# A change to a kernel

A Trainium2 kernel in raw Bass. Each change is traced through the code before it is run; then its result is given, and at the end why.

## The inputs

From the reference program:

~~~python
kernel_name = 'mk_xattn_ffn_d4_seqx_r8_6f6f52'
~~~

The reference program's inputs, by name, type and shape:

~~~text
x: float32 [4, 256, 256]
ctx_2048: float32 [4, 256, 256]
mask_BxSx4224_bf0: bool [4, 256, 528]
L0_xattn_Wq: float32 [256, 256]
L0_xattn_Wk: float32 [64, 256]
L0_xattn_Wv: float32 [64, 256]
L0_xattn_Wfc: float32 [256, 256]
L0_xattn_bfc: float32 [256]
L0_ffn_gate_w: float32 [256, 8]
L0_ffn_w1: float32 [8, 256, 128]
L0_ffn_b1: float32 [8, 128]
L0_ffn_w2: float32 [8, 128, 256]
L0_ffn_b2: float32 [8, 256]
L0_ffn_shared_w1: float32 [256, 256]
L0_ffn_shared_b1: float32 [256]
L0_ffn_shared_w2: float32 [256, 256]
L0_ffn_shared_b2: float32 [256]
L1_xattn_wq: float32 [256, 256]
L1_xattn_wk: float32 [256, 256]
L1_xattn_wv: float32 [256, 256]
L1_xattn_wo: float32 [256, 256]
L1_ffn_w1: float32 [1024, 256]
L1_ffn_w2: float32 [256, 1024]
L2_xattn_Wq: float32 [256, 256]
L2_xattn_Wk: float32 [256, 256]
L2_xattn_Wv: float32 [256, 256]
L2_ffn_W_fc: float32 [1024, 256]
L2_ffn_W_proj: float32 [256, 1024]
L3_xattn_Wq: float32 [256, 256]
L3_xattn_bq: float32 [256]
L3_xattn_Wkv: float32 [256, 512]
L3_xattn_bkv: float32 [512]
L3_xattn_Wp: float32 [256, 256]
L3_xattn_bp: float32 [256]
L3_ffn_router_w: float32 [256, 8]
L3_ffn_w1: float32 [8, 256, 1024]
L3_ffn_w2: float32 [8, 512, 256]
L3_ffn_w_gate: float32 [256, 1024]
L3_ffn_w_up: float32 [256, 1024]
L3_ffn_w_down: float32 [1024, 256]
~~~

## The kernel

This version passes the check below. Parts that the changes do not touch are left out, as marked.

~~~python
from contextlib import ExitStack
import numpy as np
import concourse.bass as bass
from concourse import mybir
F32 = mybir.dt.float32
BF16 = mybir.dt.bfloat16
U8, U16 = mybir.dt.uint8, mybir.dt.uint16
U32 = mybir.dt.uint32
I32 = mybir.dt.int32
ACT = mybir.ActivationFunctionType
ALU = mybir.AluOpType
AX = mybir.AxisListType
P = 128
BATCH, SEQ, D = 4, 256, 256
TOK = BATCH * SEQ
NT = TOK // P
NC = D // P
HALF = TOK // 2
# ... lines 19 to 21 left out
class Core:
    def __init__(self, nc, ctx):
        self.nc, self.ctx, self.serial, self.used, self.old = nc, ctx, 0, [], []
        self.X = self.sb(ctx, "X", [P, NT, D], F32)
        self.XN = self.sb(ctx, "XN", [P, NT, D], F32)
        self.XT = self.sb(ctx, "XT", [P, NC, TOK], F32)
# ... lines 28 to 30 left out
        self.W = [self.sb(ctx, "W0", [P, 5632], F32)[:, :], both[:, NC * TOK:NC * TOK + 5632]]
# ... lines 32 to 35 left out
        self.magic = self.sb(ctx, "magic", [P, 2], F32)
        self.ST = self.sb(ctx, "ln_st", [P, NT, 6], F32)
        self.PS = ctx.enter_context(nc.psum_tensor("PS", [P, 8, 512], F32))
# ... lines 39 to 44 stand in the diff
    def sem(self, name):
        self.serial += 1
        handle = self.nc.alloc_semaphore(f"{name}_{self.serial}")
        self.used.append(handle)
        return handle
# ... lines 50 to 59 left out
    def bank(self, b):
        return self.PS[:, b, :]
# ... lines 62 to 65 left out
        self.eng, self.sem, self.n = eng, sem, 0
# ... lines 67 to 70 left out
def setup(core, dram):
    nc = core.nc
    zeroed, made, iota_done = (core.sem(n) for n in ("zeroed", "made", "iota_done"))
    loaded = [core.sem(f"loaded{i}") for i in range(4)]
    with ExitStack() as ctx:
        iota_i = core.sb(ctx, "iota_i", [P, 8], I32)
        with nc.Block() as block:
            @block.sync
            def _(sp):
                for i in range(4):
                    sp.dma_start(core.X[:, 2 * i:2 * i + 2, :], dram["x"][2 * i * P:2 * (i + 1) * P, :].rearrange(
                        "(t p) d -> p t d", p=P)).then_inc(loaded[i], 16)
# ... lines 83 to 90 left out
            def _(dve):
# ... lines 92 to 98 left out
                for t in range(NT):
                    dve.wait_ge(loaded[t // 2], 16)
# ... lines 101 to 104 left out
def project_tokens(pe, core, src, Wm, C, first_bank, tiles):
    for t in tiles:
        b, o = first_bank + t // 2, (t % 2) * D
        for c in range(NC):
# ... lines 109 to 120 stand in the diff
        SD = core.sb(ctx, "ln_sd", [P, NT], F32)
        RS = core.sb(ctx, "ln_rs", [P, NT], F32)
        SH = core.sb(ctx, "ln_sh", [P, NT], F32)
        def features(half, c):
            return core.XT[:, c, half * HALF:(half + 1) * HALF], core.bank(2 * half + c)
# ... lines 126 to 135 stand in the diff
                    pool.sem_clear(handle)
            @block.tensor
            def _(pe):
                if ahead is not None:
                    project_tokens(pe, core, core.CT, ahead, ahead.shape[2], 4, range(0, NT))
                if ahead_features is not None:
                    for th in range(2):
                        project_features(pe, core, core.CT, ahead_features, 0, th, 4 + th)
# ... lines 144 to 152 left out
                if ahead_features is not None:
                    for th in range(2):
                        project_features(pe, core, core.CT, ahead_features, 1, th, 6 + th)
            @block.scalar
            def _(act):
                for half in range(2):
                    T = slice(HN * half, HN * half + HN)
                    act.wait_ge(aggr, HN * (half + 1))
                    act.activation(SD[:, T], MV[:, T, 1], ACT.Sqrt, bias=core.ln_eps[:, 0:1]).then_inc(std, 1)
                    act.wait_ge(shift, half + 1)
# ... lines 163 to 165 left out
                for half in range(2):
                    dst, src = features(half, 0)
# ... lines 168 to 170 left out
            def _(dve):
                for half in range(2):
                    T = slice(HN * half, HN * half + HN)
                    for t in range(HN * half, HN * half + HN):
                        dve.bn_aggr(MV[:, t, :], core.ST[:, t, :]).then_inc(aggr, 1)
                    dve.wait_ge(std, half + 1)
                    dve.reciprocal(RS[:, T], SD[:, T]).then_inc(rstd, 1)
                    dve.wait_ge(rstd, half + 1)
                    dve.scalar_tensor_tensor(out=SH[:, T], in0=MV[:, T, 0], scalar=-1.0, in1=RS[:, T],
                                             op0=ALU.mult, op1=ALU.mult).then_inc(shift, 1)
# ... lines 181 to 183 left out
                for half in range(2):
                    dst, src = features(half, 1)
# ... lines 186 to 188 left out
def out_project(core, Wo, bias_dram):
    nc = core.nc
    start, transposed, evacuated, projected, loaded, biased, added = (core.sem(n) for n in (
        "start", "transposed", "evacuated", "projected", "loaded", "biased", "added"))
    with ExitStack() as ctx:
        BB = core.sb(ctx, "bias_all", [P, D], F32)
        with nc.Block() as block:
            @block.sync
            def _(sp):
                sp.dma_start(BB[:, :], bias_dram.partition_broadcast(P)).then_inc(loaded, 16)
# ... lines 199 to 218 left out
            def _(act):
                act.preload_act_table_set("sqrt_and_others")
                for half in range(2):
                    act.wait_ge(transposed, 2 * half + 1)
                    act.activation(core.XT[:, 0, half * HALF:(half + 1) * HALF], core.bank(2 * half),
                                   ACT.Copy).then_inc(evacuated, 1)
            @block.vector
            def _(dve):
                for half in range(2):
                    dve.wait_ge(transposed, 2 * half + 2)
                    dve.tensor_copy(core.XT[:, 1, half * HALF:(half + 1) * HALF],
                                    core.bank(2 * half + 1)).then_inc(start, 1)
                dve.wait_ge(loaded, 16)
# ... lines 232 to 246 left out
def attention_l0(core, Wq, Wk, Wv, VE, q8, k8, ones_dram, scale, prefetch):
# ... lines 248 to 251 left out
    units = [("k", 0, KD, th) for th in range(2)] + [("q", c, P, th) for c in range(NC) for th in range(2)]
    NU = len(units)
# ... lines 254 to 257 left out
    shared = []
# ... lines 259 to 284 left out
    with ExitStack() as ctx:
# ... lines 286 to 294 left out
        E = core.sb(ctx, "E", [P, ERING, PER, SEQ], F32)
# ... lines 296 to 301 left out
        with nc.Block() as block:
            @block.sync
            def _(sp):
# ... lines 305 to 346 left out
                for n in range(HALVES):
                    load_max(n)
                    g = n // 2
                    if n % 2 and g >= 1:
                        if g + RING - 1 < GROUPS:
                            load(g + RING - 1)
                        for dst, src in prefetch[g - 1::GROUPS - 1]:
                            sp.dma_start(dst, src).then_inc(prefetched, 16)
                sp.wait_ge(prefetched, 16 * len(prefetch))
            @block.tensor
            def _(pe):
                def wait_shared(event):
                    n = place_of[event]
                    if n >= 3:
                        kind, i = shared[n - 3]
                        pe.wait_ge({"max": maxed, "turn_max": max_out, "turn": normed}[kind], i + 1)
# ... lines 363 to 399 left out
                for u, (name, oc, m, th) in enumerate(units):
                    Wm, src = (Wk, core.CT) if name == "k" else (Wq, core.XT)
# ... lines 402 to 468 left out
            def _(act):
                def copy_max(n):
# ... lines 471 to 474 left out
                    act.activation(MT[:, h, :], core.bank_bf16(shared_bank(("turn_max", n)))[0:PARTS * PER, 0:HALF],
                                   ACT.Copy).then_inc(max_out, 1)
                def take_sum(s):
# ... lines 478 to 481 left out
                    act.activation(OS[:, g % 2, b * SEQ:(b + 1) * SEQ], core.PS[:, 4, 0:SEQ],
                                   ACT.Copy).then_inc(summed, 1)
                for n in range(NU + 1):
                    if n < NU:
                        m = units[n][2]
                        act.wait_ge(projected, n + 1)
                        act.activation(part(n, 0), core.PS[0:m, n, :], ACT.Copy).then_inc(high, 1)
                    if n >= 1:
                        u, m = n - 1, units[n - 1][2]
                        act.wait_ge(rest, u + 1)
                        act.activation(part(u, 1), R[0:m, u, :], ACT.Copy).then_inc(middle, 1)
# ... lines 493 to 545 left out
        ins = pe.matmul(core.bank(bank), Wm[:, c, oc * P:(oc + 1) * P], src[:, c, th * HALF:(th + 1) * HALF],
                        start=(c == 0), stop=(c == NC - 1))
    return ins
def attention_l2(core, Wq, Wv, q8, k8, block_mean, zeros, eps, scale, ffn_weights):
# ... lines 550 to 555 left out
    units = [(name, oc, th) for oc in range(NC) for name in ("k", "q") for th in range(2)]
    NU = len(units)
# ... lines 558 to 571 left out
    with ExitStack() as ctx:
# ... lines 573 to 581 left out
        E = core.sb(ctx, "E", [P, ERING, PER, SEQ], F32)
# ... lines 583 to 598 left out
        SC = core.sb(ctx, "group_scale", [P, 32], BF16)
        with nc.Block() as block:
            @block.sync
            def _(sp):
                def store(T, dst, oc, i, last, stored):
                    sp.wait_ge((high, middle, low)[i], last + 1)
                    sp.dma_start(dst[32 * oc:32 * oc + 32, i], T[:, oc, i, :]).then_inc(stored, 16)
# ... lines 606 to 645 left out
            def _(pe):
# ... lines 647 to 672 left out
                for th in range(2):
                    project_features(pe, core, core.XT, Wq, 0, th, th).then_inc(q_projected, 1)
# ... lines 675 to 680 left out
                for th in range(2):
                    project_features(pe, core, core.XT, Wq, 1, th, 4 + th).then_inc(q_projected, 1)
# ... lines 683 to 714 left out
            def _(pool):
# ... lines 716 to 722 left out
                def cast_weights(i):
                    if i == 0:
                        for stored in stored_k0:
# ... lines 726 to 731 stand in the diff
                def sign_weights(i):
                    pool.wait_ge(below, 4 * (i + 1))
                    pool.tensor_tensor(ABOVE, ABOVE, BELOW, ALU.subtract).then_inc(signed, 1)
                    if i:
                        pool.wait_ge(w_turned, 16 * i)
                def weight_signs(i):
                    pool.wait_ge(signed, i + 1)
                    pool.tensor_tensor(by_group(QW), by_group(ABOVE), SC[:, :].unsqueeze(2).to_broadcast([P, 32, GROUP]),
# ... lines 740 to 762 left out
            def _(act):
# ... lines 764 to 772 left out
                for u in range(NU):
# ... lines 774 to 776 left out
                    act.activation(SD[:, u % 2, :], core.bank(mean_bank(u)), ACT.Ln, bias=EP[:, 0:1]).then_inc(logged, 1)
# ... lines 778 to 790 left out
            def _(dve):
# ... lines 792 to 828 left out
                def quantise_weights(i, m):
# ... lines 830 to 835 left out
                    elif m == 4:
# ... lines 837 to 839 left out
                        dve.tensor_scalar(SC[:, :], GS[:, :], 1.0 / GROUP, 1e-8, ALU.mult, ALU.max).then_inc(scaled_w, 1)
# ... lines 841 to 870 left out
def moe_gelu(core, ctx, W1, W2, B1, B2, GW):
    nc = core.nc
    E, EX = 8, 10
    logits, taken, vmax, diff, ex, gated, turned, turned_out, up, acted, down, added, biased, completed = (core.sem(n) for n in (
        "logits", "taken", "vmax", "diff", "ex", "gated", "turned", "turned_out", "up", "acted", "down", "added",
        "biased", "completed"))
    units = [(e, th) for e in range(EX) for th in range(2)]
    NU = len(units)
# ... lines 879 to 886 left out
    H = core.sb(ctx, "hidden", [P, 2, HALF], F32)
    with nc.Block() as block:
        @block.tensor
        def _(pe):
            def go_down(u):
                e, th = units[u]
                pe.wait_ge(acted, u + 1)
                if u == 1:
                    pe.wait_ge(taken, 1)
                if u >= 2:
                    pe.wait_ge(added, 4 * (u - 1))
                for j in range(4):
                    ins = pe.matmul(core.PS[:, 4 + 2 * (u % 2) + j // 2, (j % 2) * D:(j % 2 + 1) * D],
                                    H[:, u % 2, j * P:(j + 1) * P], W2[:, e, :], start=True, stop=True)
                ins.then_inc(down, 1)
# ... lines 902 to 927 left out
        def _(act):
            act.wait_ge(diff, 1)
            act.activation(EG[:, :], DF[:, :], ACT.Exp).then_inc(ex, 1)
            for u, (e, th) in enumerate(units):
                act.wait_ge(up, u + 1)
                if u >= 2:
                    act.wait_ge(down, u - 1)
                act.activation(H[:, u % 2, :], core.bank(u % 4), ACT.Gelu, bias=B1[:, e:e + 1]).then_inc(acted, 1)
# ... lines 936 to 940 left out
        def _(dve):
# ... lines 942 to 965 left out
            for u, (e, th) in enumerate(units):
                dve.wait_ge(down, u + 1)
# ... lines 968 to 983 left out
def route(core, ctx, GW, slots, bank):
    nc = core.nc
    E, BLOCKS = 8, slots // P
# ... lines 987 to 998 left out
    BEFORE = core.sb(ctx, "before", [P, P], F32)
# ... lines 1000 to 1010 left out
    def pool_part(pool):
# ... lines 1012 to 1016 left out
        pool.iota(BI[:, :], pattern=[[1, BLOCKS]], base=0, channel_multiplier=0).then_inc(made, 1)
# ... lines 1018 to 1061 left out
    def dve_place(dve):
# ... lines 1063 to 1072 left out
        chain(dve.tensor_tensor(AT[:, :, :], core.PS[:, bank, 0:NT * E].rearrange("p (t e) -> p t e", e=E),
# ... lines 1074 to 1084 left out
def moe_silu(core, ctx, W1, WGU, WD, GW, xs, ys, out):
    nc = core.nc
    HID, HC = 512, 4
# ... lines 1088 to 1103 stand in the diff
        core.sem(n) for n in ("scattered", "x_turned", "x_out", "up", "silued", "hidden", "h_turned", "h_out",
                              "down", "y_out", "merged"))
    x_in = [core.sem(f"x_in{i}") for i in range(XRING)]
    y_stored = [core.sem(f"y_stored{i}") for i in range(YRING)]
    gathered = [core.sem(f"gathered{t}") for t in range(NT)]
    with nc.Block() as block:
        @block.gpsimd
        def _(pool):
# ... lines 1112 to 1115 left out
                for k in range(2):
                    pool.indirect_dma_start(xs, bass.IndirectOffsetOnAxis(ap=SLOT[k][:, t:t + 1], axis=0),
                                            core.XN[:, t, :], None).then_inc(scattered, 16)
# ... lines 1119 to 1125 stand in the diff
                                            bass.IndirectOffsetOnAxis(ap=SLOT[k][:, t:t + 1], axis=0)
                                            ).then_inc(gathered[t], 16)
        @block.sync
        def _(sp):
            sp.wait_ge(scattered, 16 * 2 * NT)
            for b in range(BLOCKS):
# ... lines 1132 to 1139 left out
        def _(pe):
# ... lines 1141 to 1149 left out
            def go_up(u):
                kind, half, i = units[u]
                if u >= 2:
                    pe.wait_ge(hidden, u - 1)
                if kind == "block":
                    if i == 0:
                        pe.wait_ge(routed, 1)
                    pe.wait_ge(x_out, i + 1)
                    expert[i] = pe.value_load(EB[0:1, i:i + 1], min_val=0, max_val=7)
# ... lines 1159 to 1191 stand in the diff
                if n < NU:
# ... lines 1193 to 1213 stand in the diff
                    if b >= 2:
# ... lines 1215 to 1230 stand in the diff
            def merge(t):
                dve.wait_ge(gathered[t], 32)
                for k, Y in enumerate((Y1, Y2)):
                    if k:
                        dve.wait_ge(merged, 2 * t + 1)
                    dve.scalar_tensor_tensor(out=core.X[:, t, :], in0=Y[:, t, :], scalar=G[k][:, t:t + 1],
                                             in1=core.X[:, t, :], op0=ALU.mult, op1=ALU.add).then_inc(merged, 1)
            dve_choose(dve)
# ... lines 1239 to 1252 stand in the diff
                        dve.tensor_copy(YB[:, i % YRING, :], core.PS[:, 7, 0:D]).then_inc(y_out, 1)
# ... lines 1254 to 1262 stand in the diff
    with ExitStack() as ctx:
        QT = core.sb(ctx, "l1_QT", [P, NC, TOK], F32)
        KT = core.sb(ctx, "l1_KT", [P, NC, TOK], F32)
# ... lines 1266 to 1268 left out
        E = core.sb(ctx, "l1_E", [P, 2, 2 * SEQ], F32)
# ... lines 1270 to 1281 left out
        with nc.Block() as block:
            @block.sync
            def _(sp):
                sp.dma_start(VC[:, :, :], dram["ctx"].rearrange("(t p) d -> p t d", p=P)).then_inc(vc_in, 16)
                sp.wait_ge(vc_in, 16)
                for c in range(NC):
                    sp.wait_ge(v3_rounded, c + 1)
                    sp.dma_start_transpose(VI[:, :, c * P:(c + 1) * P], VQ[:, c, :]).then_inc(v3_turned, 16)
# ... lines 1290 to 1323 left out
            def _(act):
# ... lines 1325 to 1327 left out
                for n, dst, src in copies():
                    if n % 2 == 0:
                        act.wait_ge(projected, n + 1)
                        act.activation(dst, src, ACT.Copy).then_inc(copied_a, 1)
# ... lines 1332 to 1342 left out
            def _(dve):
# ... lines 1344 to 1348 left out
                for n, dst, src in copies():
                    if n % 2 == 1:
                        dve.wait_ge(projected, n + 1)
                        dve.tensor_copy(dst, src).then_inc(copied_v, 1)
# ... lines 1353 to 1355 left out
        with nc.Block() as block:
# ... lines 1357 to 1406 left out
            def _(act):
                for t in range(NT + 2):
# ... lines 1409 to 1414 left out
                    if 1 <= t < NT + 1:
# ... lines 1416 to 1419 left out
                        act.activation(ET[:, u % 2].rearrange("p k q -> p (k q)"), core.bank(2 + u % 2),
                                       ACT.Copy).then_inc(turned_out, 1)
                act.preload_act_table_set("sqrt_and_others")
            @block.vector
            def _(dve):
# ... lines 1425 to 1433 left out
                for t in range(NT + 3):
                    if t < NT:
                        dve.wait_ge(scored, t + 1)
                        dve.reduce_max(NM[:, t:t + 1], core.bank(t % 2), axis=AX.X).then_inc(maxed, 1)
# ... lines 1438 to 1455 left out
def ffn_ternary(core, W1, W2):
    nc = core.nc
    HID = 4 * D
    HC = HID // P
    with ExitStack() as ctx:
# ... lines 1461 to 1472 left out
        H = core.sb(ctx, "h_all", [P, NT, HID], F32)
# ... lines 1474 to 1544 left out
        up, once, twice, weights, squared, squared_v, maxed, rooted, rounded, quant, turned, turned_out, down, added = (
# ... lines 1546 to 1548 left out
        with nc.Block() as block:
# ... lines 1550 to 1580 left out
            def _(act):
# ... lines 1582 to 1598 left out
                for t in range(NT):
                    act.wait_ge(turned, t + 1)
                    if t >= 2:
                        act.wait_ge(down, t - 1)
                    act.activation(HQT[:, t % 2].rearrange("p k q -> p (k q)"), core.bank_bf16(4 + t % 2),
                                   ACT.Copy).then_inc(turned_out, 1)
            @block.vector
            def _(dve):
                chain = Chain(dve, core.sem("dve_chain"))
                ternary(dve, chain, 1, W2, T2).then_inc(weights, 1)
# ... lines 1609 to 1622 left out
                for t in range(NT + 2):
                    if t < NT:
# ... lines 1625 to 1629 left out
                        dve.tensor_scalar(HQ[:, t % 2, :], H[:, t, :], -MAGIC, None, ALU.add).then_inc(quant, 1)
                    if t >= 2:
                        u = t - 2
                        dve.wait_ge(down, u + 1)
# ... lines 1634 to 1641 left out
def ffn_relu2(core, W1, W2, bk, k16, experts, spare):
    nc = core.nc
    HID = 4 * D
    HC = HID // P
# ... lines 1646 to 1658 left out
    units = [(th, k) for th in range(2) for k in range(HC)]
    NU = len(units)
    down_bank = lambda t: core.PS[:, 3 + t // 2, (t % 2) * D:(t % 2 + 1) * D] if t < 4 else core.PS[
        :, (2, 5, 6, 7)[t - 4], 0:D]
    with ExitStack() as ctx:
        R = core.sb(ctx, "relu", [P, 2, HALF], F32)
        H = core.sb(ctx, "h", [P, 2, HC, HALF], F32)
# ... lines 1666 to 1681 left out
        with nc.Block() as block:
            @block.sync
            def _(sp):
                for dst, src in experts[:SOON]:
                    sp.dma_start(dst, src).then_inc(core.experts_in, 16)
# ... lines 1687 to 1702 left out
                for dst, src in experts[SOON:]:
                    sp.dma_start(dst, src).then_inc(core.experts_in, 16)
# ... lines 1705 to 1707 left out
            def _(pe):
# ... lines 1709 to 1716 left out
                def go_down(t, k):
                    return pe.matmul(down_bank(t).rearrange("p (c n) -> p c n", c=NC),
                                     H[:, t // 4, k, (t % 4) * P:(t % 4 + 1) * P], down_weights[:, :, k, :],
                                     start=(k == 0), stop=(k == HC - 1))
                def mean(th):
                    pe.wait_ge(pooled, HC * (th + 1))
# ... lines 1723 to 1728 left out
                pe.wait_ge(squared, HC)
                pe.wait_ge(k_copied, NT // 2)
                for j in range(4):
                    for k in range(HC):
                        ins = go_down(j, k)
                    ins.then_inc(down, 1)
# ... lines 1735 to 1740 left out
                for k in range(HC):
                    pe.wait_ge(squared, HC + k + 1)
                    for t in range(4, 8):
                        ins = go_down(t, k)
                        if k == HC - 1:
                            ins.then_inc(down, 1)
# ... lines 1747 to 1760 left out
            def _(act):
# ... lines 1762 to 1765 left out
                for n in range(NU + 1):
                    if n < NU:
# ... lines 1768 to 1770 left out
                        act.activation(R[:, n % 2, :], core.bank(n % 2), ACT.Relu).then_inc(relued, 1)
                    if n >= 1:
# ... lines 1773 to 1777 left out
                        act.activation(S4[:, u % 2, :], H[:, th, k, :], ACT.Square).then_inc(quart, 1)
                    if 11 <= n <= 14:
                        b = n - 11
                        act.wait_ge(k_back, b + 1)
                        act.activation(pair(KP[:, 0], b), pair(KB, b), ACT.Copy).then_inc(k_high, 1)
                    if 13 <= n <= 16:
                        b = n - 13
                        act.wait_ge(k_rest, b + 1)
                        act.activation(pair(KP[:, 1], b), pair(KR, b), ACT.Copy).then_inc(k_middle, 1)
# ... lines 1787 to 1789 left out
            def _(dve):
# ... lines 1791 to 1821 left out
                for n, (th, k) in enumerate(units):
                    dve.wait_ge(relued, n + 1)
                    dve.tensor_tensor(H[:, th, k, :], R[:, n % 2, :], R[:, n % 2, :], ALU.mult).then_inc(squared, 1)
# ... lines 1825 to 1827 left out
                for th in range(2):
                    T = slice(4 * th, 4 * th + 4)
                    dve.wait_ge(meaned, th + 1)
                    dve.tensor_scalar(MS[:, T], core.PS[:, th, 0:4], 1.0 / HID, EPS, ALU.mult, ALU.add
# ... lines 1832 to 1835 left out
                    for t in range(4 * th, 4 * th + 4):
                        dve.wait_ge(down, t + 1)
                        dve.scalar_tensor_tensor(out=core.X[:, t, :], in0=down_bank(t), scalar=RS[:, t:t + 1],
                                                 in1=core.X[:, t, :], op0=ALU.mult, op1=ALU.add).then_inc(added, 1)
                        if t:
                            dve.wait_ge(added, t)
# ... lines 1842 to 1848 stand in the diff
    LN255 = float(np.log(255.0))
    KB = TOK // P
    RING, SRING, ERING, TRING, CRING = 4, 3, 4, 5, 4
    CAST_LAG, LAG, QUICK = 6, 8, 2
    QS = 1.0 / 127.0
    units = [(h, t) for h in range(HEADS) for t in range(NT)]
    NU = len(units)
# ... lines 1856 to 1862 left out
        "cleared", "scored", "maxed", "biased", "exped", "cast_p", "cast_v", "mixed", "inverted", "normed"))
    with ExitStack() as ctx:
# ... lines 1865 to 1871 stand in the diff
        EP = core.sb(ctx, "l3_EP", [P, TRING, KB, P, 2], U8)
        ET = core.sb(ctx, "l3_ET", [P, CRING, KB, P], BF16)
# ... lines 1874 to 1877 left out
        S = lambda u: core.PS[:, 2 * (u % SRING):2 * (u % SRING) + 2, :].rearrange("p b n -> p (b n)")
# ... lines 1879 to 1881 left out
        scale_of = lambda h, t: SQS[:, t * HEADS + h:t * HEADS + h + 1]
# ... lines 1883 to 1888 left out
        with nc.Block() as block:
            @block.sync
            def _(sp):
                def load_k(h):
                    sp.dma_start(K[0:ROWS, h % RING, :], ks[h]).then_inc(q_in[h % RING], 16)
# ... lines 1894 to 1904 left out
                for dst, src in experts[:QUICK]:
                    sp.dma_start(dst, src).then_inc(core.experts_in, 16)
# ... lines 1907 to 1910 left out
                for m in range(NU // 2):
# ... lines 1912 to 1920 left out
                    if t == NT // 2 and QUICK + h < len(experts):
                        dst, src = experts[QUICK + h]
                        sp.dma_start(dst, src).then_inc(core.experts_in, 16)
                sp.wait_ge(core.experts_in, all_experts)
# ... lines 1925 to 1937 left out
            def _(pe):
                for half in range(2):
                    project_tokens(pe, core, core.XT, Wq, D, 0, range(4 * half, 4 * half + 4)).then_inc(projected, 1)
# ... lines 1941 to 1974 left out
            def _(act):
                for half in range(2):
                    act.wait_ge(q_turned, 2 * half + 1)
                    act.activation(QT[:, 0, half * HALF:(half + 1) * HALF], core.bank_bf16(4 + 2 * half)[:, 0:HALF],
                                   ACT.Copy).then_inc(out_a, 1)
# ... lines 1980 to 1988 left out
            def _(dve):
                for half in range(2):
                    dve.wait_ge(projected, half + 1)
                    dve.tensor_tensor(half_of(QF, half), core.PS[:, 2 * half:2 * half + 2, :].rearrange(
                        "p b (u d) -> p (b u) d", d=D), bq.unsqueeze(1).to_broadcast([P, 4, D]), ALU.add).then_inc(q_copied, 1)
# ... lines 1994 to 2000 left out
                    dve.reciprocal(of_heads(IQ, half), of_heads(SQS, half)).then_inc(q_inverse, 1)
# ... lines 2002 to 2033 left out
def layers_kernel(nc, dram, scratch, out):
    with ExitStack() as ctx:
        core = Core(nc, ctx)
        slot = [0]
        def place(specs):
            W = core.W[slot[0] % 2]
            slot[0] += 1
            at, views, loads = 0, {}, []
            for name, src in specs:
                if src.shape[0] % P == 0:
                    c, n = src.shape[0] // P, src.shape[1]
                    v = W[:, at:at + c * n].rearrange("p (c n) -> p c n", c=c)
                    loads.append((v, src.rearrange("(c p) n -> p c n", p=P)))
                    at += c * n
                else:
                    r, n = src.shape
                    v = W[0:r, at:at + n]
                    loads.append((v, src))
                    at += n
                views[name] = v
            assert at <= (5632 if slot[0] % 2 == 0 else 4352), at
            return views, loads
        kept = core.W[0][:, 4352:5632]
        Wk3, Wv3 = (kept[:, 2 * D * i:2 * D * (i + 1)].rearrange("p (c n) -> p c n", c=NC) for i in range(2))
        bk3, bv3 = kept[:, 4 * D:5 * D], core.sb(ctx, "L3bv", [P, NC], F32)[:, :]
# ... lines 2059 to 2065 stand in the diff
            w2 = core.sb(c0, "L0w2", [P, 10, D], F32)
            b1 = core.sb(c0, "L0b1", [P, 10], F32)
            b2 = core.sb(c0, "L0b2", [10, D], F32)
            for e in range(8):
                loads.append((w1[:, :, e * P:(e + 1) * P], dram["L0w1"][e].rearrange("(c p) n -> p c n", p=P)))
            loads.append((w1[:, :, 8 * P:10 * P], dram["L0sw1"].rearrange("(c p) n -> p c n", p=P)))
            loads.append((w2[:, 0:8, :], dram["L0w2"].rearrange("e p n -> p e n")))
            loads.append((w2[:, 8:10, :], dram["L0sw2"].rearrange("(e p) n -> p e n", p=P)))
            loads.append((b1[:, 0:8], dram["L0b1T"]))
            loads.append((b1[:, 8:10], dram["L0sb1T"]))
            loads.append((b2[0:8, :], dram["L0b2"]))
            loads.append((b2[8:9, :], dram["L0sb2"]))
            loads.append((b2[9:10, :], dram["zero_row"]))
            loads.append((Wv3, dram["L3Wv"].rearrange("(c p) n -> p c n", p=P)))
            loads.append((Wk3, dram["L3Wk"].rearrange("(c p) n -> p c n", p=P)))
            loads.append((bk3, dram["L3bk"]))
            loads.append((bv3, dram["L3bvT"]))
            with ExitStack() as c1:
                VE = core.sb(c1, "L0VE", [P, NT, 8, 32], F32)
                attention_l0(core, w["L0WqT"], w["L0WkT"], w["L0WvT"], VE, scratch["q0"], scratch["k0"],
# ... lines 2086 to 2089 left out
            w_next, loads = place([(n, dram[n]) for n in ("L1wqT", "L1wkT", "L1wvT", "L1woT")])
# ... lines 2091 to 2093 left out
        w = w_next
        w_next, loads = place([(n, dram[n]) for n in ("L1w1T", "L1w2T")])
        VI = core.sb(ctx, "L3VI", [P, NT, D], BF16)
        SV = core.sb(ctx, "L3SV", [P, NC], F32)
        layer_norm(core, loads, ahead_features=Wv3)
        attention_l1(core, dram, w["L1wqT"], w["L1wkT"], w["L1wvT"], w["L1woT"], scratch["xs"], bv3, VI[:, :, :],
                     SV[:, :])
        core.recycle()
        w = w_next
        w_next, loads = place([(n, dram[n]) for n in ("L2WqT", "L2WkT", "L2WvT")])
        layer_norm(core, loads)
        ffn_ternary(core, w["L1w1T"], w["L1w2T"])
        core.recycle()
        w = w_next
        w_next, loads = place([(n, dram[n]) for n in ("L2W1", "L2W2")])
        layer_norm(core, loads, ahead_features=w["L2WkT"])
        attention_l2(core, w["L2WqT"], w["L2WvT"], scratch["q2"], scratch["k2"], dram["block_mean"], dram["zero_rows"],
# ... lines 2111 to 2141 stand in the diff
        @block.vector
        def _(dve):
            for c in range(NC):
                dve.tensor_scalar(Wm[:, c, :], Wm[:, c, :], SV[:, c:c + 1], None, ALU.mult)
def kernel(**inputs):
# ... lines 2147 to 2177 left out
    dram = {k: nc.dram_tensor(k, v.shape, mybir.dt.from_np(v.dtype), kind="ExternalInput").ap()
            for k, v in arrays.items()}
    scratch = {n: nc.dram_tensor(n, s, BF16, kind="Internal").ap() for n, s in (
        ("q2", (64, PARTS, 4, TOK)), ("k2", (64, PARTS, 4, TOK)), ("q0", (64, PARTS, 4, TOK)), ("k0", (64, PARTS, TOK)),
        ("k16", (16, 48, TOK)))}
    for n in ("xs", "ys"):
        scratch[n] = nc.dram_tensor(n, (2 * TOK + 7 * P, D), F32, kind="Internal").ap()
# ... lines 2185 to 2188 left out
~~~

## The check

Each version is built for the chip and then run in the instruction-level simulator with its race detector on. The run must end, and the outputs must be finite and agree with the reference within bounds. A version can fail by a data race, a semaphore race, a deadlock, NaN or inf, wrong values, a read of memory that it has not written, or a refusal by the build. The simulator fills memory that was never written with NaN and refuses most reads of bytes that still belong to an earlier tile. The race detector takes semaphore waits and drains, with what follows from them, as order. Queue order serves between TensorE's matmuls and transposes, except in the row-tile case below; on another engine it does not order a compute instruction's write after an earlier compute instruction's read, whatever the distance. It also counts as data races, when nothing orders them, two engines on one PSUM bank and 32-partition quadrant, reads included; two matmuls from different row tiles of one tiling mode into one bank and quadrant; and two Pool instructions in which different Q7 cores both read or both write the same 16 partitions, the cores being counted from each operand's start partition. A wait on an engine's compute instruction covers its earlier compute instructions. Most reads of SBUF or PSUM bytes last written under another tensor's name are refused, padding included.

## Change 1, to the kernel above

~~~diff
--- before.py
+++ after.py
@@ -39,6 +39,7 @@
         self.out_stored = nc.alloc_semaphore("out_stored")
         self.xs_cleared = nc.alloc_semaphore("xs_cleared")
         self.experts_in = nc.alloc_semaphore("experts_in")
+        self.weights_in, self.weights_sent = nc.alloc_semaphore("weights_in"), 0
     def sb(self, ctx, name, shape, dt):
         self.serial += 1
         return ctx.enter_context(self.nc.sbuf_tensor(f"sb_{name}_{self.serial}", shape, dt))
@@ -109,12 +110,13 @@
             ins = pe.matmul(core.PS[:, b, o:o + C], src[:, c, t * P:(t + 1) * P], Wm[:, c, :],
                             start=(c == 0), stop=(c == NC - 1))
     return ins
-def layer_norm(core, weights, ahead=None, ahead_features=None):
+def layer_norm(core, weights, ahead=None, ahead_features=None, at_once=False):
     nc = core.nc
     HN = NT // 2
     old = core.take_old()
-    aggr, std, rstd, shift, transposed, loaded = (core.sem(n) for n in (
-        "aggr", "std", "rstd", "shift", "transposed", "loaded"))
+    aggr, std, rstd, shift, transposed = (core.sem(n) for n in ("aggr", "std", "rstd", "shift", "transposed"))
+    sent_by_now = core.weights_sent
+    core.weights_sent += 16 * len(weights)
     normed_a, normed_v = core.sem("normed_a"), core.sem("normed_v")
     with ExitStack() as ctx:
         MV = core.sb(ctx, "ln_mv", [P, NT, 2], F32)
@@ -126,10 +128,12 @@
         with nc.Block() as block:
             @block.sync
             def _(sp):
+                if sent_by_now:
+                    sp.wait_ge(core.weights_in, sent_by_now)
                 for dst, src in weights:
-                    sp.dma_start(dst, src).then_inc(loaded, 16)
-                if weights:
-                    sp.wait_ge(loaded, 16 * len(weights))
+                    sp.dma_start(dst, src).then_inc(core.weights_in, 16)
+                if at_once:
+                    sp.wait_ge(core.weights_in, core.weights_sent)
             @block.gpsimd
             def _(pool):
                 for handle in old:
@@ -726,6 +730,7 @@
                             pool.wait_ge(stored, 16)
                         pool.wait_ge(stored_q0, 16 * PARTS)
                         pool.wait_ge(stored_1, 16 * 2 * PARTS)
+                        pool.wait_ge(core.weights_in, core.weights_sent)
                     else:
                         pool.wait_ge(below, 4 * i)
                     pool.tensor_copy(WB, ffn_weights[i].rearrange("p a b -> p (a b)")).then_inc(cast, 1)
@@ -1088,16 +1093,29 @@
     G, SLOT, EB, routed, pe_logits, pe_counts, act_route, dve_choose, dve_place, pool_route = route(
         core, ctx, GW, xs.shape[0], 4)
     BLOCKS = EB.shape[1]
-    units = ([("shared", 0, t) for t in range(NT)] + [("block", None, b) for b in range(BLOCKS)]
-             + [("shared", 1, t) for t in range(NT)])
+    SC = 2 * HC
+    units = ([("shared", 0, k) for k in range(SC)] + [("block", None, b) for b in range(BLOCKS)]
+             + [("shared", 1, k) for k in range(SC)])
     NU = len(units)
-    block_unit = lambda b: NT + b
+    block_unit = lambda b: SC + b
+    downs_at = [[] for n in range(NU + 2)]
+    for b in range(BLOCKS):
+        downs_at[block_unit(b) + 2].append(("block", b))
+    for t in range(4):
+        downs_at[SC + 1 + t].insert(0, ("shared", t))
+        downs_at[NU + 1].append(("shared", 4 + t))
+    downs = [d for at in downs_at for d in at]
+    down_count = {d: i + 1 for i, d in enumerate(downs)}
     XRING, YRING = 4, 3
     XB = core.sb(ctx, "block_x", [P, XRING, D], F32)
     XBT = core.sb(ctx, "block_xT", [P, 2, NC, P], F32)
     H = core.sb(ctx, "hidden", [P, 2, HID], F32)
     HT = core.sb(ctx, "hidden_T", [P, 2, HC, P], F32)
+    HS = core.sb(ctx, "shared_hidden_T", [P, SC, HALF], F32)
     YB = core.sb(ctx, "block_y", [P, YRING, D], F32)
+    def hidden_of(n):
+        kind, half, i = units[n]
+        return HS[:, i, :] if kind == "shared" else H[:, i % 2, :]
     Y1 = core.XN
     Y2 = W1[:, 0, :].rearrange("p (t d) -> p t d", d=D)
     (scattered, x_turned, x_out, up, silued, hidden, h_turned, h_out, down, y_out, merged) = (
@@ -1119,7 +1137,7 @@
             pool.wait_ge(scattered, 16 * 2 * NT)
             for r in range(YRING):
                 pool.wait_ge(y_stored[r], 16 * ((BLOCKS - 1 - r) // YRING + 1))
-            pool.wait_ge(down, block_unit(BLOCKS))
+            pool.wait_ge(down, down_count[("block", BLOCKS - 1)])
             for t in range(NT):
                 for k, Y in enumerate((Y1, Y2)):
                     pool.indirect_dma_start(Y[:, t, :], None, ys,
@@ -1159,33 +1177,35 @@
                 for side in range(2):
                     for c in range(NC):
                         if kind == "shared":
-                            x = core.XT[:, c, i * P:(i + 1) * P]
-                            w = WGU[:, side, c, half * HID:(half + 1) * HID]
+                            x = WGU[:, side, c, i * P:(i + 1) * P]
+                            w = core.XT[:, c, half * HALF:(half + 1) * HALF]
                         else:
                             x = XBT[:, i % 2, c, :]
                             w = W1[:, bass.ds(expert[i], 1), (c * 2 + side) * HID:(c * 2 + side + 1) * HID
                                    ].rearrange("p e n -> p (e n)")
                         ins = pe.matmul(core.bank(2 * (u % 2) + side), x, w, start=(c == 0), stop=(c == NC - 1))
                 ins.then_inc(up, 1)
-            def turn_hidden(u):
-                pe.wait_ge(hidden, u + 1)
-                if u >= 2:
-                    pe.wait_ge(h_out, u - 1)
+            def turn_hidden(b):
+                pe.wait_ge(hidden, block_unit(b) + 1)
+                if b >= 2:
+                    pe.wait_ge(h_out, b - 1)
                 for k in range(HC):
-                    ins = pe.transpose(core.PS[:, 5 + u % 2, k * P:(k + 1) * P], H[:, u % 2, k * P:(k + 1) * P],
+                    ins = pe.transpose(core.PS[:, 5 + b % 2, k * P:(k + 1) * P], H[:, b % 2, k * P:(k + 1) * P],
                                        core.identf[:, :])
                 ins.then_inc(h_turned, 1)
-            def go_down(u):
-                kind, half, i = units[u]
-                pe.wait_ge(h_out, u + 1)
-                if u >= 1:
-                    pe.wait_ge(y_out, u)
-                for k in range(HC):
-                    if kind == "shared":
-                        w = WD[:, half * HC + k, :]
-                    else:
+            def go_down(kind, i):
+                if down_count[(kind, i)] >= 2:
+                    pe.wait_ge(y_out, down_count[(kind, i)] - 1)
+                if kind == "shared":
+                    pe.wait_ge(hidden, SC if i < 4 else NU)
+                    for k in range(SC):
+                        ins = pe.matmul(core.PS[:, 7, 0:D], HS[:, k, (i % 4) * P:(i % 4 + 1) * P], WD[:, k, :],
+                                        start=(k == 0), stop=(k == SC - 1))
+                else:
+                    pe.wait_ge(h_out, i + 1)
+                    for k in range(HC):
                         w = core.W2E[:, bass.ds(expert[i], 1), k * D:(k + 1) * D].rearrange("p e n -> p (e n)")
-                    ins = pe.matmul(core.PS[:, 7, 0:D], HT[:, u % 2, k, :], w, start=(k == 0), stop=(k == HC - 1))
+                        ins = pe.matmul(core.PS[:, 7, 0:D], HT[:, i % 2, k, :], w, start=(k == 0), stop=(k == HC - 1))
                 ins.then_inc(down, 1)
             pe_logits(pe)
             for n in range(NU + 2):
@@ -1193,21 +1213,28 @@
                     go_up(n)
                 if n == 1:
                     pe_counts(pe)
-                if 1 <= n <= NU:
-                    turn_hidden(n - 1)
+                if 1 <= n <= NU and units[n - 1][0] == "block":
+                    turn_hidden(units[n - 1][2])
+                for d in downs_at[n]:
+                    if d[0] == "shared":
+                        go_down(*d)
                 if n + 1 < NU and units[n + 1][0] == "block":
                     turn_x(units[n + 1][2])
-                if n >= 2:
-                    go_down(n - 2)
+                for d in downs_at[n]:
+                    if d[0] == "block":
+                        go_down(*d)
         @block.scalar
         def _(act):
             act_route(act)
             for n in range(NU + 1):
                 if n < NU:
+                    kind, half, i = units[n]
                     act.wait_ge(up, n + 1)
-                    if n >= 2:
-                        act.wait_ge(h_turned, n - 1)
-                    act.activation(H[:, n % 2, :], core.bank(2 * (n % 2)), ACT.Silu).then_inc(silued, 1)
+                    if kind == "block" and i >= 2:
+                        act.wait_ge(h_turned, i - 1)
+                    if kind == "shared" and half:
+                        act.wait_ge(down, down_count[("shared", 3)])
+                    act.activation(hidden_of(n), core.bank(2 * (n % 2)), ACT.Silu).then_inc(silued, 1)
                 if n + 1 < NU and units[n + 1][0] == "block":
                     b = units[n + 1][2]
                     act.wait_ge(x_turned, b + 1)
@@ -1215,16 +1242,16 @@
                         act.wait_ge(up, block_unit(b - 2) + 1)
                     act.activation(XBT[:, b % 2].rearrange("p c n -> p (c n)"), core.PS[:, 4, 0:D], ACT.Copy
                                    ).then_inc(x_out, 1)
-                if n >= 1:
-                    u = n - 1
-                    act.wait_ge(h_turned, u + 1)
-                    if u >= 2:
-                        act.wait_ge(down, u - 1)
-                    act.activation(HT[:, u % 2].rearrange("p k n -> p (k n)"), core.bank(5 + u % 2), ACT.Copy
+                if n >= 1 and units[n - 1][0] == "block":
+                    b = units[n - 1][2]
+                    act.wait_ge(h_turned, b + 1)
+                    if b >= 2:
+                        act.wait_ge(down, down_count[("block", b - 2)])
+                    act.activation(HT[:, b % 2].rearrange("p k n -> p (k n)"), core.bank(5 + b % 2), ACT.Copy
                                    ).then_inc(h_out, 1)
                 if n >= 3 and units[n - 3][0] == "block":
                     b = units[n - 3][2]
-                    act.wait_ge(y_out, n - 2)
+                    act.wait_ge(y_out, down_count[("block", b)])
                     act.dma_start(ys[b * P:(b + 1) * P, :], YB[:, b % YRING, :]).then_inc(y_stored[b % YRING], 16)
         @block.vector
         def _(dve):
@@ -1239,14 +1266,12 @@
             for n in range(NU + 2):
                 if n < NU:
                     dve.wait_ge(silued, n + 1)
-                    dve.tensor_tensor(H[:, n % 2, :], H[:, n % 2, :], core.bank(2 * (n % 2) + 1), ALU.mult
+                    dve.tensor_tensor(hidden_of(n), hidden_of(n), core.bank(2 * (n % 2) + 1), ALU.mult
                                       ).then_inc(hidden, 1)
                 if n == 1:
                     dve_place(dve)
-                u = n - 2
-                if u >= 0:
-                    kind, half, i = units[u]
-                    dve.wait_ge(down, u + 1)
+                for kind, i in downs_at[n]:
+                    dve.wait_ge(down, down_count[(kind, i)])
                     if kind == "block":
                         if i >= YRING:
                             dve.wait_ge(y_stored[i % YRING], 16 * (i // YRING))
@@ -1254,9 +1279,12 @@
                     else:
                         dve.tensor_tensor(core.X[:, i, :], core.X[:, i, :], core.PS[:, 7, 0:D], ALU.add
                                           ).then_inc(y_out, 1)
-                        if half:
-                            dve.wait_ge(y_out, u + 1)
+                        dve.wait_ge(y_out, down_count[(kind, i)])
+                        if i >= 4:
                             merge(i)
+                if n == NU - SC + 7:
+                    for t in range(4):
+                        merge(t)
 def attention_l1(core, dram, Wq, Wk, Wv, Wo, xs, bv3, VI, SV):
     nc = core.nc
     scale = 1.0 / np.sqrt(D).item()
@@ -1842,7 +1870,7 @@
                             core.row_stats(dve, t - 1)
                 dve.wait_ge(added, NT)
                 core.row_stats(dve, NT - 1)
-def attention_l3(core, Wq, bq, ks, VI, SQS, experts, all_experts):
+def attention_l3(core, Wq, bq, ks, VI, SQS, experts, all_experts, spare):
     nc = core.nc
     HEADS, HD = 16, 16
     ROWS, WARM = 48, 12
@@ -1865,7 +1893,7 @@
         Q = core.sb(ctx, "l3_Q", [P, RING, TOK], BF16)
         K = core.sb(ctx, "l3_K", [P, RING, TOK], BF16)
         QF = core.XN
-        QI = core.sb(ctx, "l3_qi", [P, NT, D], BF16)
+        QI = spare.bitcast(BF16).rearrange("p (t d) -> p t d", d=D)
         QT = core.sb(ctx, "l3_qt", [P, NC, TOK], BF16)
         IQ = core.sb(ctx, "l3_iq", [P, NT * HEADS], F32)
         E = core.sb(ctx, "l3_E", [P, ERING, TOK, 2], U8)
@@ -2059,7 +2087,7 @@
         w, loads = place([(n, dram[n]) for n in ("L0WqT", "L0WkT", "L0WvT", "L0WfcT")])
         setup(core, dram)
         loads.append((core.CT, dram["ctxT"].rearrange("(c p) t -> p c t", p=P)))
-        layer_norm(core, loads)
+        layer_norm(core, loads, at_once=True)
         w_next, loads = place([("L0gate", dram["L0gate"])])
         with ExitStack() as c0:
             w1 = core.sb(c0, "L0w1", [P, NC, 10 * P], F32)
@@ -2111,31 +2139,34 @@
                      1e-6, 8 ** -0.5, (w_next["L2W1"], w_next["L2W2"]))
         core.recycle()
         w = w_next
-        w_next, loads = place([(n, dram[n]) for n in ("L3Wq", "L3Wp", "L3bq")])
+        w_next, loads = place([(n, dram[n]) for n in ("L3Wq", "L3bq")])
+        w_next["L3Wp"] = Wv3
+        loads.append((Wv3, dram["L3Wp"].rearrange("(c p) n -> p c n", p=P)))
         layer_norm(core, loads, ahead=Wk3)
         W1 = core.sb(ctx, "L3w1", [P, 8, NC * 2 * 512], F32)
         first_half = [(W1[:, e, c * 4 * D:(c + 1) * 4 * D], dram["L3w1"][e, c * P:(c + 1) * P, :])
                       for e in range(8) for c in range(NC)]
         second_half = [(core.W2E[:, e, :].rearrange("p (c n) -> p c n", n=D), dram["L3w2"][e].rearrange(
             "(c p) n -> p c n", p=P)) for e in range(8)]
-        ffn_relu2(core, w["L2W1"], w["L2W2"], bk3, scratch["k16"], first_half, core.W[0][:, 5 * D:4352])
+        ffn_relu2(core, w["L2W1"], w["L2W2"], bk3, scratch["k16"], first_half, core.W[0][:, 3 * D:3 * D + 3 * TOK])
         core.recycle()
         w = w_next
         layer_norm(core, [])
+        router = core.sb(ctx, "L3router", [P, NC, 8], F32)
+        WD = core.sb(ctx, "L3wd", [P, 8, D], F32)
+        WGU = core.W[0][:, 0:4 * TOK].rearrange("p (s c n) -> p s c n", s=2, c=NC)
+        shared = [(router[:, :, :], dram["L3router"].rearrange("(c p) n -> p c n", p=P)),
+                  (WGU[:, 0], dram["L3wg"].rearrange("(c p) n -> p c n", p=P)),
+                  (WGU[:, 1], dram["L3wu"].rearrange("(c p) n -> p c n", p=P)),
+                  (WD[:, :, :], dram["L3wd"].rearrange("(c p) n -> p c n", p=P))]
         with ExitStack() as c4:
             SQS = core.sb(c4, "L3SQS", [P, NT * 16], F32)
-            attention_l3(core, w["L3Wq"], w["L3bq"][:, 0, :], scratch["k16"], VI, SQS[:, :], second_half,
-                         16 * len(first_half + second_half))
+            attention_l3(core, w["L3Wq"], w["L3bq"][:, 0, :], scratch["k16"], VI, SQS[:, :], second_half + shared,
+                         16 * len(first_half + second_half + shared), core.W[0][:, 3 * D:3 * D + TOK])
             scale_rows(core, w["L3Wp"], SV)
         out_project(core, w["L3Wp"], dram["L3bp"])
         core.recycle()
-        router = core.sb(ctx, "L3router", [P, NC, 8], F32)
-        WD = core.sb(ctx, "L3wd", [P, 8, D], F32)
-        WGU = core.W[0][:, 0:4 * TOK].rearrange("p (s c n) -> p s c n", s=2, c=NC)
-        layer_norm(core, [(router[:, :, :], dram["L3router"].rearrange("(c p) n -> p c n", p=P)),
-                          (WGU[:, 0], dram["L3wg"].rearrange("(c p) n -> p c n", p=P)),
-                          (WGU[:, 1], dram["L3wu"].rearrange("(c p) n -> p c n", p=P)),
-                          (WD[:, :, :], dram["L3wd"].rearrange("(c p) n -> p c n", p=P))])
+        layer_norm(core, [])
         moe_silu(core, ctx, W1, WGU, WD, router, scratch["xs"], scratch["ys"], out)
 def scale_rows(core, Wm, SV):
     with core.nc.Block() as block:
~~~

### Trace

1. Hunks in order.
- `Core`: a lasting semaphore `weights_in` and a build-time counter `weights_sent`.
- `layer_norm` head: per-call `loaded` goes, `at_once` and `sent_by_now` arrive.
- `layer_norm` sync: waits for earlier loads, sends new ones, waits for those only if `at_once`.
- `cast_weights(0)`: Pool waits on `weights_in`.
- `moe_silu`: shared units become 8 hidden chunks per half, with new `HS`, `downs_at`, `down_count`. PE, ACT, DVE and Pool waits are renumbered. Banks 0-3, 5-7.
- `attention_l3`: `QI` moves into `spare` in W0.
- `layers_kernel`: first norm `at_once`; L3Wp goes into `Wv3`; the `ffn_relu2` spare moves; router, WD and WGU load with the experts.

2. `moe_silu` counts. `xs` has 2*1024 + 7*128 = 2944 rows, so BLOCKS = 23, SC = 8, NU = 39 and `block_unit(b)` = 8 + b. Block b goes down at n = 10 + b, the last at n = 32. Shared 0..3 go down at n = 9..12 ahead of that n's block, and shared 4..7 at n = 40. Counts: shared0 = 1, shared1 = 2, block0 = 3, shared2 = 4, block1 = 5, shared3 = 6, block2 = 7. PE issues shared before block inside each n, and DVE walks `downs_at[n]` in the same order, so the bank 7 handshake through `y_out` agrees.

3. Can that loop deadlock? At n = 9 PE does `go_up(9)`, then `turn_hidden(0)` on `hidden` 9, then shared 0 on `hidden` 8, with no `y_out` wait. ACT at n = 9 needs `up` 10 and `x_turned` 3; PE's `turn_x(2)` comes after shared 0, which waits on nothing later. At n = 10, shared 1 needs `y_out` 1, which DVE gives at n = 9 after multiply 9; block 0 needs `h_out` 1, given by ACT at n = 9. At n = 12, block 2's `y_out` 6 comes from shared 3 in DVE's same trip, whose multiply 12 needs `up` 13, already issued. At n = 40, shared 4..7 wait on `hidden` 39. No cycle is visible.

4. Are the rings reused safely? Block b writes `H[:, b % 2]` after `h_turned` b - 1. HT is rewritten after `down_count[("block", b - 2)]`. Banks 5 and 6 are rewritten after `h_out` b - 1. HS half 1 is rewritten after `down_count[("shared", 3)]`, when all four first-half consumers are complete. Up banks wait for `hidden` u - 1. YB at b = 3 waits `y_stored[0]` 16; ACT issued that store at n = 11, before DVE's n = 13. These close.

5. Merges. DVE merges t = 0..3 at n = 39 - 8 + 7 = 38, after the last block down at 32 and the last ACT store at 33, so Pool's gathers can finish. `merged` counts stay monotone: 0..3, then 4..7 at n = 40. Each shared add is followed by its own `y_out` wait before the merge. Pool overwrites `W1[:, 0]` after block 22's down, which on in-order PE covers all block up matmuls. The values match the old form: WGU chunk i as stationary gives hidden rows transposed over 512 tokens, and eight chunks accumulate against WD.

6. W0 layout in layer 3. L3Wq takes 512 columns and L3bq 256, so 768 = 3*D. The `ffn_relu2` spare is 768..3840, below 4352; `Wv3` is 4352..4864 and Wk3 starts at 4864. Thus loading L3Wp into `Wv3` while PE projects with Wk3 does not collide, and Wv3's own reader was an earlier block. QI is 1024 fp32 columns, or 2048 bf16 = 8*256, at 768..1792, and is written in this version before its use.

7. WGU covers 0..4096, over L3Wq, L3bq and QI, and loads during `attention_l3`. `experts` has 12 entries; with QUICK = 2, entries 8..11 go out at h = 6..9, t = 4. WGU[:, 0] is entry 9, at h = 7. Its readers are the opening projection, bias add and Q turns. The sync waits in the head loop are left out, but work at h = 7 lies far beyond those reads, and reused scores and exponent rings presumably force them complete. The final count 16*28 matches 16 + 8 + 4 loads. Space grows by 8 KiB for WD and 16 KiB for HS against 4 KiB removed; the total cannot be formed from the printed lines.

8. Now the weight loads, where a wait was removed. Slots alternate: L0 in W0 (`at_once`), L0gate in W1 (the printed `attention_l0` awaits its `prefetched` loads), L1wq.. in W0, L1w1.. in W1, L2Wq/Wk/Wv in W0, L2W1/L2W2 in W1, L3Wq.. in W0. A load sent in one norm is awaited by SP in the next norm's block: `sp.wait_ge(core.weights_in, sent_by_now)`. The count is the full sum of everything in flight, so partial increments cannot satisfy it, and no semaphore race follows. Consumers in a block after that norm are ordered behind SP's arrival at the block end.

9. Who reads weights sooner than one norm later? `cast_weights(0)` reads L2W1 in `attention_l2`; it has the new Pool wait with `weights_sent` as traced, which includes them. L3Wq, L3bq and L3Wp are read after `layer_norm(core, [])`. These close.

10. Who reads weights inside the norm itself? `ahead_features=Wv3` and `ahead=Wk3` read weights loaded as early as layer 0, which closes. The third is `layer_norm(core, loads, ahead_features=w["L2WkT"])`. L2WkT was sent by the norm before `ffn_ternary`: `layer_norm(core, loads)` with `at_once` False, so that block no longer waits for it. `ffn_ternary` is not in the diff and so has no wait on `weights_in`.

11. In the reading norm, the PE body opens with `if ahead_features is not None:` and `project_features(pe, core, core.CT, ahead_features, 0, th, 4 + th)`. Nothing precedes it on PE. The wait on `sent_by_now` stands in SP's body of the same block, and SP signals nothing to PE afterwards. Is PE ordered with the DMA by some other path? The block boundaries around `ffn_ternary` order the engines, but a DMA's bytes are ordered by its completion semaphore: the Trainium skill's DMA page states that the full increment is what says data has landed, and that sharing a queue or engine is no substitute. The printed code agrees: `experts_in` loads cross block ends and are awaited explicitly.

12. So the DMA write of W0's L2WkT columns and PE's LDWEIGHTS read of them have no order. In simulated time the load probably landed during the ternary layer, so values would be right and no NaN would show. The detector nevertheless has two accesses without order, on every schedule. The old `sp.wait_ge(loaded, 16 * len(weights))` was the line that ordered them.

13. Weighing: the MoE rework closes by count, and the space sum and WGU overlap rest on unseen lines with no evidence against them. The fault met first is the unawaited read of L2WkT by PE in the norm of layer 2, certain unless a block end itself waits for outstanding DMAs, which no printed line suggests. The forecast is a data race.

Verdict before the run: it fails with a data race (chance of passing: 12 in 100).

### Result

The version failed with a data race.

~~~text
RaceCondition: Single-core race (core 0)
READ(sb_W0_5) without proper synchronization with prior op WRITE(sb_W0_5) that updates weights_in to 208, but this READ only waited on weights_in >= 176. The prior op is SDMA packets on HWDGE queue of SP (qSPDynamicHW) engines 0,1,2,3,4,5,6,7,8,9,10,11,12,13,14,15 (#148 on engine 0).
Prior Instruction I-3750 :  SP DMACopy out=[dt.float32@sb_W0_5_set+512:[[5632, 128], [256, 2], [1, 256]]] in=[dt.float32@L2WkT_set:[[256, 128], [32768, 2], [1, 256]]] queue=qSPDynamicHW mode=Copy oob_is_err=True cce_op=AluOpType.bypass single_packet=False ant_dge_precooked=True  update:S[weights_in]+=16
Current Instruction I-4411 :  PE Matmult out=[dt.float32@PS_set+2048:[[4096, 128], [1, 512]]] in=[dt.float32@sb_W2E_4_set:[[8192, 128], [1, 512]], dt.float32@sb_W0_5_set+512:[[5632, 128], [1, 128]]] start_tensor_calc=True stop_tensor_calc=False tile_size=(128, 128) tile_position=(0, 0) 
~~~

## Trying a fix

Steps 10 and 11 found it: I-3750 loads L2WkT into `sb_W0_5` and raises `weights_in` to 208; PE's I-4411 reads it having waited only for 176. PE must wait for `sent_by_now` before its early projection; no other printed norm reads such fresh weights.

~~~diff
--- before.py
+++ after.py
@@ -144,4 +144,5 @@
                     project_tokens(pe, core, core.CT, ahead, ahead.shape[2], 4, range(0, NT))
                 if ahead_features is not None:
+                    pe.wait_ge(core.weights_in, sent_by_now)
                     for th in range(2):
                         project_features(pe, core, core.CT, ahead_features, 0, th, 4 + th)
~~~

The layer 2 norm has `sent_by_now` at 224, all eleven loads up to 176 plus the three L2 loads, so the wait covers L2WkT's 208. SP sends newer loads only after waiting for the same count, so their increments come after the counted ones and race with nothing. No cycle arises. The remaining risk is a hidden later fault: unseen readers of the ffn weights in `attention_l2`, or SP's unprinted waits before WGU overwrites QI and L3Wq. Chance of passing: 72 in 100.

The patched version passed the check.

The patched version passed the check; it was not run on a chip. The patch cures the fault, since PE waits for the full 224 before it reads L2WkT. It orders a little more than it must: in the norm that reads `Wv3` it adds a wait for loads newer than any that projection uses, and in layer 2 it also covers L2WqT and L2WvT. The run did not test the Pool wait of the change on its own.

## Why change 1 failed

The deciding rule is that of the Trainium skill's page on DMA bandwidth and descriptors: data has landed only once the full completion increment is waited for. Before the change, `sp.wait_ge(loaded, 16 * len(weights))` in the issuing norm's block did that ahead of every later reader. A chip has the same missing order, so stale weights are possible there, though the long ternary layer makes them unlikely.

The trace in hindsight. The forecast was right, and by the real cause. Steps 10 and 11 decided it: the L2WkT read heads the PE body while the wait is SP's alone. The message also bears out step 8, that SP's wait reaches the other engines in later blocks, and answers the doubt in step 13: block ends did not wait for the outstanding load.

Step 6 has two regions swapped: "`Wv3` is 4352..4864 and Wk3 starts at 4864". `kept` begins with Wk3 at 4352..4864, and Wv3 is 4864..5376. So L3Wp goes to the latter, still clear of Wk3, and the conclusion holds.

Step 7's "Space grows by 8 KiB for WD and 16 KiB for HS against 4 KiB removed" is false as one sum. Attention gains 8 KiB for WD plus a small router and loses 4; the MoE, where WD already lived, gains the 16 KiB. The patched version fits.

Step 7's "presumably" on the WGU overlap rested on left-out lines; the patched version's pass showed no race there.

To carry over. When the wait for a DMA load is moved from the block that issues it to a later block, list every reader of the loaded buffer and check that each engine that reads in that later block, or before it, first waits for the full count or for a signal given after such a wait. A wait in another engine's body of the same block does not by itself order the read.
